# A change to a kernel

A Trainium2 kernel in raw Bass. Each change is traced through the code before it is run; then its result is given, and at the end why.

## The inputs

From the reference program:

~~~python
kernel_name = 'mk_adj_ffn_d1_adj_r2_8a59fe'
~~~

The reference program's inputs, by name, type and shape:

~~~text
x: float32 [8, 2048, 128]
adj: float32 [2048, 2048]
L0_gnn_W: float32 [128, 128]
L0_ffn_router_w: float32 [8, 128]
L0_ffn_w1: float32 [8, 128, 128]
L0_ffn_b1: float32 [8, 128]
L0_ffn_w2: float32 [8, 128, 128]
L0_ffn_b2: float32 [8, 128]
~~~

## The kernel

This version passes the check below. Parts that the changes do not touch are left out, as marked.

~~~python
import concourse.bass as bass
from concourse import mybir
from contextlib import ExitStack
FP32 = mybir.dt.float32
FP32R = mybir.dt.float32r
ALU = mybir.AluOpType
ACT = mybir.ActivationFunctionType
AX = mybir.AxisListType
P = 128
class Plan:
    pass
def wait(eng, semaphore, n):
    if not isinstance(n, int) or n > 0:
        eng.wait_ge(semaphore, n)
def block(m, k):
    return 16 * k + m if k < 8 else 16 * m + k - 120
def gnn_moe_kernel(nc, x, adj, gnn_w, router_w, w1, b1, w2, b2, out):
    B, N, D = x.shape
    E = router_w.shape[0]
    MB = N // P
    CW = 512
    Q = CW // P
    U = 2 * MB
    v = Plan()
    v.x, v.adj, v.gnn_w, v.router_w, v.w1, v.b1, v.w2, v.b2, v.out = x, adj, gnn_w, router_w, w1, b1, w2, b2, out
    v.B, v.N, v.D, v.E, v.MB, v.CW, v.Q, v.U = B, N, D, E, MB, CW, Q, U
    v.EPS = 1e-5
    assert D == P and MB == 16 and B == 2 * Q and E == 8
    v.s_dram = nc.dram_tensor("s_scratch", (MB, P, 2, MB, P), FP32, kind="Internal").ap()
    v.z_dram = nc.dram_tensor("z_scratch", (U, P, 2, CW), FP32, kind="Internal").ap()
    v.c_dram = nc.dram_tensor("c_scratch", (U, 3 * E, CW), FP32, kind="Internal").ap()
    v.res_dram = nc.dram_tensor("res_scratch", (U, P, CW), FP32, kind="Internal").ap()
    v.x_units = x.rearrange("(h q) (n p) f -> h n p q f", q=Q, p=P)
    v.out_units = out.rearrange("(h q) (n p) f -> h n p q f", q=Q, p=P)
    ctx = ExitStack()
    with ctx:
        limit = nc.sbuf_usable_end
        cursor = [nc.sbuf_base]
        def sb(name, shape, dt, at=None):
            c = cursor if at is None else at
            size = 4
            for n in shape[1:]:
                size *= n
            c[0] = (c[0] + 63) // 64 * 64
            t = nc.alloc_sbuf_tensor_at(name, shape, dt, offset=c[0])
            c[0] += size
            return t
        def sem(name):
            return ctx.enter_context(nc.semaphore(name))
        v.banks = [ctx.enter_context(nc.psum_tensor(f"bank{i}", [P, 512], FP32)) for i in range(8)]
        v.ident = sb("ident", [P, P], FP32)
        v.one_col = sb("one_col", [P, 1], FP32)
        v.neg_half = sb("neg_half", [P, MB], FP32)
        v.rev_iota = sb("rev_iota", [P, MB, E], FP32)
        v.gnn_w_sb = sb("gnn_w_sb", [P, P], FP32)
        v.mean_of = sb("mean_of", [P, P], FP32)
        v.rwt_sb = sb("rwt_sb", [P, E], FP32)
        v.b1_sb = sb("b1_sb", [P, E], FP32)
        v.d_inv = sb("d_inv", [P, MB], FP32)
        v.d_out = sb("d_out", [P, MB], FP32)
        v.deg_neg = sb("deg_neg", [P, MB], FP32)
        cursor[0] = (cursor[0] + 63) // 64 * 64
        tri_at = cursor[0]
        v.s_tri = sb("s_tri", [P, 136, P], FP32)
        v.y1 = [sb(f"y1_{m}", [P, 2, CW], FP32R, [tri_at + (128 - 8 * m) * P * 4]) for m in range(MB)]
        v.y1_whole = [sb(f"y1_whole{m}", [P, CW], FP32, [tri_at + (128 - 8 * m + 4) * P * 4]) for m in range(MB)]
        y0_at = cursor[0]
        v.y0_hi = sb("y0_hi", [P, MB, CW], FP32R)
        lo_at = cursor[0]
        v.y0_lo = sb("y0_lo", [P, MB, CW], FP32R)
        v.hw0 = sb("hw0", [P, MB, CW], FP32, [lo_at])
        stage_at = [0, 0]
        v.stage = [None, None]
        for i in range(2):
            stage_at[i] = cursor[0]
            v.stage[i] = sb(f"stage{i}", [P, 2, MB, P], FP32R)
        misc = cursor[0]
        v.low, v.up = [None] * 3, [None] * 3
        ends = [0, 0, 0]
        for i, start in enumerate((y0_at, misc, stage_at[1])):
            at = [start]
            v.low[i] = sb(f"low{i}", [P, N], FP32, at)
            v.up[i] = sb(f"up{i}", [P, MB - 1, P], FP32, at)
            ends[i] = at[0]
        assert ends[0] <= y0_at + (MB // 2) * CW * 4 and ends[2] <= stage_at[1] + 2 * N * 4
        setup_at = [ends[1]]
# ... lines 87 to 92 stand in the diff
        at = [setup_at[0]]
        v.x_raw = [sb(f"x_raw{i}", [P, Q, P], FP32, at) for i in range(2)]
        early = [stage_at[0]]
        v.x_raw += [sb(f"x_raw{i}", [P, Q, P], FP32, early) for i in (2, 3)]
        v.x_t = [sb(f"x_t{i}", [P, CW], FP32, at) for i in range(2)]
        v.x_stats = sb("x_stats", [P, Q, 6], FP32, at)
        v.x_mv = sb("x_mv", [P, Q, 3], FP32, at)
        v.x_var = sb("x_var", [P, U, Q], FP32, at)
        v.x_rstd = sb("x_rstd", [P, U, Q], FP32, at)
        v.y_scale = sb("y_scale", [P, MB, Q], FP32, at)
        assert at[0] <= limit, at
        late = at[0]
        at = [misc]
        v.x_res = sb("x_res", [P, Q, P], FP32, at)
        v.x1 = sb("x1", [P, Q, P], FP32, at)
        v.z = sb("z", [P, Q, P], FP32, at)
        v.res = sb("res", [P, Q, P], FP32, at)
        v.z_t = sb("z_t", [P, CW], FP32, at)
        v.z_hl = sb("z_hl", [P, 2, CW], FP32R, at)
        v.stats = sb("stats", [P, Q, 6], FP32, at)
        v.mv = sb("mv", [P, Q, 2], FP32, at)
        v.var_eps = sb("var_eps", [P, Q], FP32, at)
        v.rstd = sb("rstd", [P, Q], FP32, at)
        T = v.T = 4 * Q
        v.logits = sb("logits", [P, T, E], FP32, at)
        assert at[0] <= setup_at[0], at
        at = [at[0]]
        v.same = sb("same", [P, T, E], FP32, at)
        v.key = sb("key", [P, T, E], FP32, at)
        v.is_1st = sb("is_1st", [P, T, E], FP32, at)
        v.others = sb("others", [P, T, E], FP32, at)
        v.is_2nd = sb("is_2nd", [P, T, E], FP32, at)
        v.shifted = sb("shifted", [P, T, E], FP32, at)
        v.expo = sb("expo", [P, T, E], FP32, at)
        v.picked = sb("picked", [P, T, E], FP32, at)
        v.top = sb("top", [P, T], FP32, at)
        v.top_key = sb("top_key", [P, T], FP32, at)
        v.sum_all = sb("sum_all", [P, T], FP32, at)
        v.sum_top = sb("sum_top", [P, T], FP32, at)
        v.guarded = sb("guarded", [P, T], FP32, at)
        v.inv_top = sb("inv_top", [P, T], FP32, at)
        v.gate_parts = sb("gate_parts", [P, T, 32], FP32, at)
        assert at[0] <= setup_at[0], (at, setup_at)
        at = [late]
        v.gate_x = sb("gate_x", [P, T, 32], FP32, at)
        assert at[0] <= limit, (at, limit)
        at = [y0_at]
        v.w1_hi = sb("w1_hi", [P, E, P], FP32R, at)
        v.w1_lo = sb("w1_lo", [P, E, P], FP32R, at)
        v.w2_hi = sb("w2_hi", [P, E, P], FP32R, at)
        v.w2_lo = sb("w2_lo", [P, E, P], FP32R, at)
        v.w_raw = sb("w_raw", [P, 2, E, P], FP32, at)
        v.b2_raw = sb("b2_raw", [2 * E, P], FP32, at)
        v.b2_lo = sb("b2_lo", [E, P], FP32R, at)
        v.b2_parts = sb("b2_parts", [P, P], FP32R, at)
        v.z_e = [sb(f"z_e{i}", [P, 2, CW], FP32R, at) for i in range(2)]
        v.c_parts = [sb(f"c_parts{i}", [P, CW], FP32R, at) for i in range(2)]
        v.r_e = [sb(f"r_e{i}", [P, CW], FP32, at) for i in range(2)]
        v.o_t = sb("o_t", [P, CW], FP32, at)
        v.fin = [sb(f"fin{i}", [P, CW], FP32, at) for i in range(2)]
        v.c_all = [sb("c_all0", [P, E, CW], FP32, at), sb("c_all1", [P, E, CW], FP32, [stage_at[1]])]
        assert at[0] <= stage_at[0], at
        R = v.R = 4
        at = [tri_at]
        v.act_h = [sb(f"act_h{i}", [P, CW], FP32, at) for i in range(R)]
        v.gated = [sb(f"gated{i}", [P, CW], FP32, at) for i in range(R)]
        v.g_hi = [sb(f"g_hi{i}", [P, CW], FP32R, at) for i in range(R)]
        v.g_lo = [sb(f"g_lo{i}", [P, CW], FP32R, at) for i in range(R)]
        assert at[0] <= y0_at, at
        setup, graph, experts = setup_stage(nc, sem, v), graph_stage(nc, sem, v), expert_stage(nc, sem, v)
        with nc.Block() as block_:
            @block_.sync
            def _(sp):
                setup.sync(sp)
                graph.sync(sp)
                experts.sync(sp)
            @block_.gpsimd
            def _(pool):
                setup.gpsimd(pool)
                graph.gpsimd(pool)
# ... lines 173 to 188 left out
def project_program(nc, sem, v):
    Q, CW, MB = v.Q, v.CW, v.MB
    ps_x, ps_p = v.banks[4], [v.banks[5] if k % 2 or k >= v.MB else v.banks[3] for k in range(v.U)]
    pr = Plan()
# ... lines 193 to 195 left out
    pr.x_mv_done = x_mv_done = sem("x_mv_done")
# ... lines 197 to 199 left out
    pr.xt_turned = xt_turned = sem("xt_turned")
    pr.xt_copied = xt_copied = sem("xt_copied")
    hw_done = sem("hw_done")
    pr.hw_kept = hw_kept = sem("hw_kept")
# ... lines 204 to 207 left out
    pr.y1_lo_done = y1_lo_done = sem("y1_lo_done")
# ... lines 209 to 226 left out
    def statistics(dve, k):
# ... lines 228 to 232 left out
        for q in range(Q):
            last = dve.bn_aggr(out=v.x_mv[:, q, 0:2], in_=v.x_stats[:, q, :])
        last.then_inc(x_mv_done, 1)
        dve.wait_ge(x_mv_done, k + 1)
        dve.tensor_reduce(out=v.x_var[:, k, :], in_=v.x_mv[:, :, 1:3], axis=AX.X, op=ALU.add).then_inc(x_var_done, 1)
# ... lines 238 to 259 left out
    def turn_x(pe, k):
        pe.wait_ge(x_in[slot(k)], loads_until(k))
        wait(pe, xt_copied, k)
        for q in range(Q):
            last = pe.transpose(ps_x[:, q * P:(q + 1) * P], v.x_raw[slot(k)][:, q, :], v.ident[:, :])
        last.then_inc(xt_turned, 1)
    def copy_x(act, k):
        act.wait_ge(xt_turned, k + 1)
        wait(act, hw_done, k - 1)
        act.activation(v.x_t[k % 2][:, :], ps_x[:, :], ACT.Copy).then_inc(xt_copied, 1)
    def project(pe, k):
        pe.wait_ge(xt_copied, k + 1)
# ... lines 272 to 279 left out
        for q in range(Q):
            last = pe.matmul(ps_p[k][:, q * P:(q + 1) * P], v.x_t[k % 2][:, q * P:(q + 1) * P], v.gnn_w_sb[:, :],
                             start=True, stop=True)
        last.then_inc(hw_done, 1)
    def keep(act, k):
# ... lines 285 to 288 left out
        else:
            act.wait_ge(x_rstd_done, k + 1)
            for q in range(Q):
                last = act.activation(v.hw0[:, m, q * P:(q + 1) * P], ps_p[k][:, q * P:(q + 1) * P], ACT.Identity,
                                      scale=v.x_rstd[:, k, q:q + 1])
            last.then_inc(hw_kept, 1)
# ... lines 295 to 312 left out
        dve.tensor_tensor(out=v.y1[m][:, 1, :], in0=v.y1_whole[m][:, :],
                          in1=v.y1[m][:, 0, :].bitcast(FP32), op=ALU.subtract).then_inc(y1_lo_done, 1)
    pr.load, pr.average_w, pr.centre_w, pr.statistics, pr.invert = load, average_w, centre_w, statistics, invert
    pr.scale_kept, pr.scale_by_d, pr.turn_x, pr.copy_x, pr.project = scale_kept, scale_by_d, turn_x, copy_x, project
    pr.keep, pr.scale, pr.high, pr.low, pr.wait_scaled = keep, scale, high, low, wait_scaled
    return pr
def stage_program(nc, sem, v):
    MB, Q = v.MB, v.Q
    ps_t = [v.banks[2], v.banks[3]]
    st = Plan()
    diag_done = sem("diag_done")
    st.s_turned = s_turned = sem("s_turned")
    st.hi_made = hi_made = sem("hi_made")
    st.lo_made = lo_made = sem("lo_made")
    st.acc_done = sem("acc_done")
    st.stage_out = [sem(f"stage_out{i}") for i in range(2)]
    def column(u):
        return MB - 1 - u
    def n_groups(u):
        return (column(u) + Q - 1) // Q
    st.groups_before = [sum(n_groups(i) for i in range(u)) for u in range(MB + 1)]
    st.ops_before = [u + st.groups_before[u] for u in range(MB + 1)]
    ops_with = [st.ops_before[u] + 2 + g for u in range(MB) for g in range(n_groups(u))]
    def direct(u):
        n = column(u)
        if n < 8:
            return v.s_tri[:, 17 * n:16 * n + 16, :]
        return v.s_tri[:, 17 * n - 120:16 * 15 + n - 120 + 1:16, :]
    def diagonal(dve, u):
        n = column(u)
        dve.wait_ge(v.deg_step, v.deg_steps_until(n))
        b = block(n, n)
        dve.scalar_tensor_tensor(out=v.s_tri[:, b, :], in0=v.ident[:, :], scalar=v.deg_neg[:, n:n + 1],
                                 in1=v.s_tri[:, b, :], op0=ALU.mult, op1=ALU.add).then_inc(diag_done, 1)
    def high_direct(act, u):
        n = column(u)
        act.wait_ge(diag_done, u + 1)
        if u == 1:
            act.wait_ge(v.summed, v.all_groups)
        wait(act, st.acc_done, u - 1)
        wait(act, st.stage_out[u % 2], 16 * (u // 2))
        act.activation(v.stage[u % 2][:, 0, n:MB, :], direct(u), ACT.Copy).then_inc(hi_made, 1)
    def low_direct(dve, u):
        n = column(u)
        dve.wait_ge(hi_made, st.ops_before[u] + 1)
        dve.tensor_tensor(out=v.stage[u % 2][:, 1, n:MB, :], in0=direct(u),
                          in1=v.stage[u % 2][:, 0, n:MB, :].bitcast(FP32), op=ALU.subtract).then_inc(lo_made, 1)
    def turn_group(pe, u, g):
        n, G = column(u), st.groups_before[u] + g
        if G >= 2:
            pe.wait_ge(lo_made, ops_with[G - 2])
        for m in range(Q * g, min(Q * g + Q, n)):
            i = m - Q * g
            last = pe.transpose(ps_t[G % 2][:, i * P:(i + 1) * P], v.s_tri[:, block(n, m), :], v.ident[:, :])
        last.then_inc(s_turned, 1)
    def high_group(act, u, g):
        n, G = column(u), st.groups_before[u] + g
        a, b = Q * g, min(Q * g + Q, n)
        act.wait_ge(s_turned, G + 1)
        act.activation(v.stage[u % 2][:, 0, a:b, :].rearrange("p m f -> p (m f)"), ps_t[G % 2][:, 0:(b - a) * P],
                       ACT.Copy).then_inc(hi_made, 1)
    def low_group(dve, u, g):
        n, G = column(u), st.groups_before[u] + g
        a, b = Q * g, min(Q * g + Q, n)
        dve.wait_ge(hi_made, ops_with[G])
        dve.tensor_tensor(out=v.stage[u % 2][:, 1, a:b, :].rearrange("p m f -> p (m f)"),
                          in0=ps_t[G % 2][:, 0:(b - a) * P],
                          in1=v.stage[u % 2][:, 0, a:b, :].rearrange("p m f -> p (m f)").bitcast(FP32),
                          op=ALU.subtract).then_inc(lo_made, 1)
    st.n_groups, st.diagonal, st.high_direct, st.low_direct = n_groups, diagonal, high_direct, low_direct
    st.turn_group, st.high_group, st.low_group = turn_group, high_group, low_group
    return st
def setup_stage(nc, sem, v):
    E, MB, CW, Q, N = v.E, v.MB, v.CW, v.Q, v.N
    low, up, s_tri, ident = v.low, v.up, v.s_tri, v.ident
    low_in = [sem(f"low_in{i}") for i in range(9)]
    up_in = [sem(f"up_in{i}") for i in range(9)]
    consts_made = sem("consts_made")
    turned = sem("turned")
    summed = v.summed = sem("summed")
# ... lines 393 to 398 stand in the diff
    d_out_made = v.d_out_made = sem("d_out_made")
    y_hi_done = sem("y_hi_done")
    y_lo_done = v.y_lo_done = sem("y_lo_done")
    small_in = v.small_in = sem("small_in")
    v.small_loads = 3
    ROWS = list(range(MB - 1, -1, -1))
    SET = [r % 3 if r < 8 else 3 + (r - 8) % 6 for r in range(MB)]
    HALVES = [(2, 0), (2, 1), (0, 0), (0, 1), (1, 0), (1, 1)]
    FREED_BY = [None, None, None, 0, 1, 2, 3, 4, 5, 5, 6, 6, 7, 7, 8, 9]
    low = low + [v.low[i][:, h * N // 2:(h + 1) * N // 2] for i, h in HALVES]
# ... lines 409 to 422 stand in the diff
    v.all_groups = first_group[MB]
    def until_row(j):
# ... lines 425 to 432 stand in the diff
        return range(job_first[r], job_first[r + 1]) if 0 <= r < MB else range(0)
    def row_part(j, a, b):
        if a < 8:
            return s_tri[:, 16 * a + j:16 * (b - 1) + j + 1:16, :]
        return s_tri[:, 16 * j + a - 120:16 * j + b - 120, :]
    def sync(sp):
        for r, j in enumerate(ROWS):
            s = SET[r]
            for k in jobs(r):
                pr.load(sp, k)
            if r >= 3:
                sp.wait_ge(summed, first_group[FREED_BY[r] + 1])
            sp.dma_start(low[s][:, 0:(j + 1) * P], v.adj[j * P:(j + 1) * P, 0:(j + 1) * P]).then_inc(low_in[s], 16)
            if j:
                sp.dma_start(up[s][:, 0:j, :],
                             v.adj[0:j * P, j * P:(j + 1) * P].rearrange("(i p) n -> p i n", p=P)).then_inc(up_in[s], 16)
    def gpsimd(pool):
        pool.memset(ident[:, :], 0.0).then_inc(consts_made, 1)
        pool.memset(v.one_col[:, :], 1.0).then_inc(consts_made, 1)
        pool.memset(v.mean_of[:, :], 1.0 / P).then_inc(consts_made, 1)
        pool.memset(v.neg_half[:, :], -0.5).then_inc(consts_made, 1)
        pool.memset(v.col_sum[:, MB - 1, :], 0.0).then_inc(consts_made, 1)
        for e in range(E):
            pool.memset(v.rev_iota[:, :, e:e + 1], float(E - e)).then_inc(consts_made, 1)
        pool.wait_ge(consts_made, 5 + E)
        pool.affine_select(out=ident[:, :], in_=ident[:, :], compare_op=ALU.not_equal, fill=1.0,
                           base=0, pattern=[[-1, P]], channel_multiplier=1).then_inc(consts_made, 1)
        def add_columns(j):
            pool.wait_ge(relued, until_row(j))
            wait(pool, col_added, 14 - j)
            for a, b in ((0, min(j, 8)), (8, j)):
                if b > a:
                    into, row = v.col_sum[:, a:b, :], row_part(j, a, b)
                    if j == MB - 2:
                        last = pool.tensor_copy(into, row)
                    else:
                        last = pool.tensor_tensor(out=into, in0=into, in1=row, op=ALU.add)
# ... lines 470 to 476 stand in the diff
            if r < 4:
                pr.invert(pool, jobs(r))
# ... lines 479 to 485 stand in the diff
            if r == 10:
                root(0)
            if r == 14:
                root(1)
        root(2)
    def scalar(act):
        act.dma_start(v.gnn_w_sb[:, :], v.gnn_w).then_inc(small_in, 16)
        with nc.allow_non_contiguous_dma(reason="small transposed constants"):
            act.dma_start(v.rwt_sb[:, :], v.router_w.rearrange("e d -> d e")).then_inc(small_in, 16)
            act.dma_start(v.b1_sb[:, :], v.b1.rearrange("e h -> h e")).then_inc(small_in, 16)
        def relu(r, j, g):
            n = first_group[r] + g
            act.wait_ge(summed, n + 1)
            row = row_part(j, Q * g, min(Q * g + Q, j + 1))
            act.activation(row, row, ACT.Relu, accum_out=v.deg_low[:, j, g:g + 1]).then_inc(relued, 1)
        def y_high(m):
            act.wait_ge(d_ready, part_of(m) + 1)
            pr.wait_scaled(act, MB - 1 - m)
            if m < 8:
                act.wait_ge(summed, first_group[12])
            act.activation(v.y0_hi[:, m, :], v.hw0[:, m, :], ACT.Identity,
                           scale=v.d_inv[:, m:m + 1]).then_inc(y_hi_done, 1)
        act.wait_ge(zeroed, 1)
        for r, j in enumerate(ROWS):
            for k in jobs(r):
                pr.copy_x(act, k)
            for g in range(n_groups(j)):
                relu(r, j, g)
# ... lines 514 to 535 stand in the diff
    def tensor(pe):
        pe.wait_ge(consts_made, 6 + E)
        def turn(r, j, g):
            n = first_group[r] + g
            s = SET[r]
            if g == 0:
                same = [i for i in range(r + 1) if SET[i] == s]
                pe.wait_ge(low_in[s], 16 * len(same))
                if j:
                    pe.wait_ge(up_in[s], 16 * len([i for i in same if ROWS[i]]))
            if n >= 3:
                pe.wait_ge(summed, n - 2)
            for k in range(Q * g, min(Q * g + Q, j + 1)):
                src = up[s][:, k, :] if k < j else low[s][:, j * P:(j + 1) * P]
                i = k - Q * g
                last = pe.transpose(ps_a[n % 3][:, i * P:(i + 1) * P], src, ident[:, :])
# ... lines 552 to 571 stand in the diff
            for k in jobs(r):
                pr.turn_x(pe, k)
                if k:
# ... lines 575 to 596 stand in the diff
            s = SET[r]
            dve.wait_ge(turned, n + 1)
            a, b = Q * g, min(Q * g + Q, j + 1)
            dve.tensor_tensor(out=row_part(j, a, b),
                              in0=ps_a[n % 3][:, 0:(b - a) * P].rearrange("p (a f) -> p a f", f=P),
                              in1=low[s][:, a * P:b * P].rearrange("p (a f) -> p a f", f=P),
# ... lines 603 to 614 stand in the diff
            dve.scalar_tensor_tensor(out=v.deg_safe[:, a:b], in0=v.deg_raw[:, a:b], scalar=0.5, in1=v.deg_none[:, a:b],
                                     op0=ALU.mult, op1=ALU.add).then_inc(deg_step, 1)
            dve.wait_ge(deg_step, first + 4)
            dve.tensor_scalar(v.deg_neg[:, a:b], v.deg_safe[:, a:b], -2.0, None, ALU.mult).then_inc(deg_step, 1)
        def outward():
            dve.wait_ge(d_ready, len(PARTS))
            dve.tensor_scalar(v.d_out[:, :], v.d_inv[:, :], -0.5, None, ALU.mult).then_inc(d_out_made, 1)
        def y_low(m):
            dve.wait_ge(y_hi_done, MB - m)
            dve.scalar_tensor_tensor(out=v.y0_lo[:, m, :], in0=v.hw0[:, m, :], scalar=v.d_inv[:, m:m + 1],
                                     in1=v.y0_hi[:, m, :].bitcast(FP32), op0=ALU.mult,
                                     op1=ALU.subtract).then_inc(y_lo_done, 1)
        pr.centre_w(dve)
        for r, j in enumerate(ROWS):
            for k in jobs(r):
                pr.statistics(dve, k)
            for g in range(n_groups(j)):
                add(r, j, g)
# ... lines 633 to 654 stand in the diff
                st.low_group(dve, 1, SECOND_AT.index(m))
            if m == 3:
                outward()
    stage = Plan()
    stage.sync, stage.gpsimd, stage.tensor, stage.scalar, stage.vector = sync, gpsimd, tensor, scalar, vector
    return stage
def graph_stage(nc, sem, v):
    B, E, MB, CW, Q, U, T = v.B, v.E, v.MB, v.CW, v.Q, v.U, v.T
    ident, pr, st = v.ident, v.pr, v.st
    acc = [v.banks[0], v.banks[1]]
    ps_z, ps_r = v.banks[6], v.banks[7]
    acc_done = st.acc_done
    stage_in = [sem(f"stage_in{i}") for i in range(2)]
    evicted = sem("evicted")
    x_res_in = sem("x_res_in")
    x1_done = sem("x1_done")
    mv_done = sem("mv_done")
    var_done = sem("var_done")
    rstd_done = sem("rstd_done")
    z_done = sem("z_done")
    res_done = sem("res_done")
    zt_done = sem("zt_done")
    z_t_done = sem("z_t_done")
    z_hi_done = sem("z_hi_done")
    z_lo_done = sem("z_lo_done")
    logits_done = sem("logits_done")
    logits_copied = sem("logits_copied")
    route_step = sem("route_step")
    shift_done = sem("shift_done")
    exp_done = sem("exp_done")
    gate_done = sem("gate_done")
    gate_turned = sem("gate_turned")
    pad_made = sem("pad_made")
    res_out = [sem(f"res_out{h}") for h in range(2)]
    z_out = [sem(f"z_out{h}") for h in range(2)]
    gate_out = [sem(f"gate_out{h}") for h in range(2)]
    gate_last = sem("gate_last")
    v.acc_done = acc_done
    v.half_stores = [[(res_out[h], 16 * MB), (z_out[h], 16 * MB), (gate_out[h], 64 * MB - 256 * h)]
                     for h in range(2)]
    v.half_stores[1].append((gate_last, 256))
    STEPS_A, STEPS_B = 11, 6
    STEPS = STEPS_A + STEPS_B
    def half(u):
        return u // MB
    def node_block(u):
        return MB - 1 - u if u < MB else u - MB
    def unit(u):
        return MB * half(u) + node_block(u)
    def jobs(u):
        return [MB + 2 * (u - 8), MB + 2 * (u - 8) + 1] if 8 <= u < MB else []
    def store_gates(eng, batch):
        eng.wait_ge(gate_turned, batch + 1)
        for u in range(4 * batch, 4 * batch + 4):
            rows = v.c_dram[unit(u)].rearrange("e (q g t) -> g e q t", q=Q, g=4)
            for g in range(4):
                eng.dma_start(rows[g], v.gate_x[32 * g:32 * g + 3 * E, Q * (u % 4):Q * (u % 4) + Q, :]).then_inc(
                    gate_last if batch == U // 4 - 1 else gate_out[half(u)], 16)
    def landed(eng, sems, u):
        if u > MB:
            eng.wait_ge(sems[1], 16 * (u - MB))
        elif u > 0:
            eng.wait_ge(sems[0], 16 * u)
    def sync(sp):
        def store_stage(u):
            sp.wait_ge(st.lo_made, st.ops_before[u + 1])
            sp.dma_start(v.s_dram[node_block(u)], v.stage[u % 2][:, :, :, :].bitcast(FP32)).then_inc(st.stage_out[u % 2], 16)
        def load_stage(n):
            s = (n + 1) % 2
            sp.wait_ge(acc_done, MB + n - 1)
            if n == 2:
                for i in range(2):
                    sp.wait_ge(st.stage_out[i], 16 * 7)
            sp.dma_start(v.stage[s][:, :, :, :].bitcast(FP32), v.s_dram[n]).then_inc(stage_in[s], 16)
        def load_x(u):
            wait(sp, x1_done, u)
            sp.dma_start(v.x_res[:, :, :], v.x_units[half(u), node_block(u)]).then_inc(x_res_in, 16)
        def store_unit(u):
            sp.wait_ge(res_done, u + 1)
            sp.dma_start(v.res_dram[unit(u)], v.res[:, :, :].rearrange("p q f -> p (q f)")).then_inc(res_out[half(u)], 16)
# ... lines 735 to 739 left out
        for u in range(U):
# ... lines 741 to 745 left out
            for k in jobs(u + 1):
# ... lines 747 to 758 left out
    def tensor(pe):
        def turn_z(u):
            pe.wait_ge(z_done, u + 1)
            wait(pe, z_t_done, u)
            for q in range(Q):
                last = pe.transpose(ps_z[:, q * P:(q + 1) * P], v.z[:, q, :], ident[:, :])
            last.then_inc(zt_done, 1)
        def route(u):
            pe.wait_ge(z_t_done, u + 1)
            wait(pe, logits_copied, u)
            for q in range(Q):
                last = pe.matmul(ps_r[:, q * E:(q + 1) * E], v.z_t[:, q * P:(q + 1) * P], v.rwt_sb[:, :],
                                 start=True, stop=True)
            last.then_inc(logits_done, 1)
        def between(u, i):
            ks = jobs(u)
# ... lines 775 to 794 left out
        pe.wait_ge(v.relued, v.all_groups)
        for u in range(U):
# ... lines 797 to 808 left out
            for i, m in enumerate(order):
# ... lines 810 to 817 left out
                last = pe.matmul(out[:, :], s_lo, y_hi, start=False, stop=(i == MB - 1))
                if i == MB - 1:
                    last.then_inc(acc_done, 1)
                between(u, i + 1)
        v.tail_tensor = {5: [(turn_z, U - 1)], 7: [(route, U - 1)]}
    def scalar(act):
# ... lines 824 to 847 left out
        for u in range(U):
            ahead = u + 1 < MB
            ks = jobs(u)
# ... lines 851 to 869 left out
    def gpsimd(pool):
        def finish_unit(u):
# ... lines 872 to 876 left out
            for q in range(Q):
                last = pool.tensor_scalar(v.z[:, q, :], v.x1[:, q, :], v.mv[:, q, 0:1], v.rstd[:, q:q + 1],
                                          ALU.subtract, ALU.mult)
            last.then_inc(z_done, 1)
            pool.wait_ge(z_done, u + 1)
            landed(pool, res_out, u)
            pool.tensor_tensor(out=v.res[:, :, :], in0=v.x1[:, :, :], in1=v.z[:, :, :], op=ALU.add).then_inc(res_done, 1)
        pool.wait_ge(v.summed, v.all_groups)
        pool.memset(v.gate_parts[:, :, 3 * E:], 0.0).then_inc(pad_made, 1)
        for u in range(U):
            if u:
                finish_unit(u - 1)
            if jobs(u + 1):
                pr.invert(pool, jobs(u + 1))
                for k in jobs(u + 1):
# ... lines 892 to 898 left out
    def vector(dve):
        def mid(u):
            dve.wait_ge(evicted, u + 1)
            dve.wait_ge(x_res_in, 16 * (u + 1))
            dve.tensor_tensor(out=v.x1[:, :, :], in0=v.x1[:, :, :], in1=v.x_res[:, :, :], op=ALU.add).then_inc(x1_done, 1)
# ... lines 904 to 908 left out
            for q in range(Q):
                last = dve.bn_aggr(out=v.mv[:, q, :], in_=v.stats[:, q, :])
            last.then_inc(mv_done, 1)
            dve.wait_ge(mv_done, u + 1)
            dve.tensor_scalar(v.var_eps[:, :], v.mv[:, :, 1], v.EPS, None, ALU.add).then_inc(var_done, 1)
# ... lines 914 to 923 left out
        def pick(batch):
            first = STEPS * batch
            dve.wait_ge(logits_copied, 4 * batch + 4)
            for n, (values, chosen) in enumerate(((v.logits, v.is_1st), (v.others, v.is_2nd))):
                k = first + 6 * n
                dve.tensor_reduce(out=v.top[:, :], in_=values[:, :, :], axis=AX.X, op=ALU.max).then_inc(route_step, 1)
# ... lines 930 to 940 left out
                dve.tensor_reduce(out=v.top_key[:, :], in_=v.key[:, :, :], axis=AX.X, op=ALU.max).then_inc(route_step, 1)
# ... lines 942 to 945 left out
                if n == 0:
                    dve.scalar_tensor_tensor(out=v.others[:, :, :], in0=chosen[:, :, :], scalar=-3.0e38, in1=values[:, :, :],
                                             op0=ALU.mult, op1=ALU.add).then_inc(route_step, 1)
                    dve.wait_ge(route_step, k + 6)
        def weigh(batch):
            first = STEPS * batch + STEPS_A
            dve.tensor_tensor(out=v.same[:, :, :], in0=v.is_1st[:, :, :], in1=v.is_2nd[:, :, :],
                              op=ALU.add).then_inc(route_step, 1)
            dve.wait_ge(exp_done, batch + 1)
            dve.tensor_reduce(out=v.sum_all[:, :], in_=v.expo[:, :, :], axis=AX.X, op=ALU.add)
            dve.wait_ge(route_step, first + 1)
            dve.tensor_tensor(out=v.picked[:, :, :], in0=v.expo[:, :, :], in1=v.same[:, :, :],
                              op=ALU.mult).then_inc(route_step, 1)
            dve.wait_ge(route_step, first + 2)
            dve.tensor_reduce(out=v.sum_top[:, :], in_=v.picked[:, :, :], axis=AX.X, op=ALU.add).then_inc(route_step, 1)
            dve.wait_ge(route_step, first + 3)
            dve.scalar_tensor_tensor(out=v.guarded[:, :], in0=v.sum_all[:, :], scalar=1e-12, in1=v.sum_top[:, :],
                                     op0=ALU.mult, op1=ALU.max).then_inc(route_step, 1)
            dve.wait_ge(route_step, first + 4)
            dve.reciprocal(v.inv_top[:, :], v.guarded[:, :]).then_inc(route_step, 1)
            dve.wait_ge(route_step, first + 5)
# ... lines 967 to 969 left out
            dve.wait_ge(route_step, first + 6)
# ... lines 971 to 981 left out
        for u in range(U):
            ahead = u + 1 < MB
            ks = jobs(u)
# ... lines 985 to 999 left out
            for k in jobs(u + 1):
# ... lines 1001 to 1014 left out
def expert_stage(nc, sem, v):
    E, MB, CW, Q, U, R = v.E, v.MB, v.CW, v.Q, v.U, v.R
    ps_h = [v.banks[2], v.banks[3]]
    ps_o = [v.banks[0], v.banks[1]]
    ps_t = v.banks[5]
# ... lines 1020 to 1074 left out
    def load_unit(sp, h, s, u):
# ... lines 1076 to 1081 left out
        for half in range(2):
            first = half * E // 2
            wait(sp, gated_done, E * (u - 2) + first + E // 2 if not known else 0)
            sp.dma_start(v.c_all[s][:, first:first + E // 2, :],
                         unit_gates[:, first:first + E // 2, :].rearrange(
# ... lines 1087 to 1125 left out
    def tensor(pe):
# ... lines 1127 to 1147 left out
        def turn_out(u):
            pe.wait_ge(ot_copied, u + 1)
            wait(pe, fin_done, u)
            for q in range(Q):
                last = pe.transpose(ps_t[:, q * P:(q + 1) * P], v.o_t[:, q * P:(q + 1) * P], v.ident[:, :])
            last.then_inc(o_turned, 1)
# ... lines 1154 to 1203 left out
    def vector(dve):
# ... lines 1205 to 1216 left out
        def finish(u, s):
# ... lines 1218 to 1220 left out
            dve.tensor_tensor(out=v.fin[s][:, :], in0=ps_t[:, :], in1=v.r_e[s][:, :], op=ALU.add).then_inc(fin_done, 1)
# ... lines 1222 to 1254 left out
~~~

## The check

Each version is built for the chip and then run in the instruction-level simulator with its race detector on. The run must end, and the outputs must be finite and agree with the reference within bounds. A version can fail by a data race, a semaphore race, a deadlock, NaN or inf, wrong values, a read of memory that it has not written, or a refusal by the build. The simulator fills memory that was never written with NaN and refuses most reads of bytes that still belong to an earlier tile.

## Change 1, to the kernel above

~~~diff
--- before.py
+++ after.py
@@ -87,6 +87,7 @@
         v.col_sum = sb("col_sum", [P, MB, P], FP32, setup_at)
         v.deg_low = sb("deg_low", [P, MB, Q], FP32, setup_at)
         v.deg_row = sb("deg_row", [P, MB], FP32, setup_at)
+        v.deg_col = sb("deg_col", [P, MB], FP32, setup_at)
         v.deg_raw = sb("deg_raw", [P, MB], FP32, setup_at)
         v.deg_none = sb("deg_none", [P, MB], FP32, setup_at)
         v.deg_safe = sb("deg_safe", [P, MB], FP32, setup_at)
@@ -393,6 +394,7 @@
     relued = v.relued = sem("relued")
     col_added = sem("col_added")
     col_done = sem("col_done")
+    row_done = sem("row_done")
     zeroed = sem("zeroed")
     deg_step = v.deg_step = sem("deg_step")
     d_ready = v.d_ready = sem("d_ready")
@@ -409,14 +411,14 @@
     up = up + [v.up[i][:, h * MB // 2:h * MB // 2 + MB // 2 - 1, :] for i, h in HALVES]
     PARTS = [(8, 16), (3, 8), (0, 3)]
     STEPS = 5
-    LAST = 5
-    EARLY_AT = ((15, 14), (13, 12))
-    EARLY = 4
+    LAST = 9
+    EARLY_AT = ((15, 14), (13, 12), (11, 10))
     SECOND_AT = (7, 5, 3, 0)
-    JOBS = [2, 2, 2, 2, 1, 1, 1, 1, 1, 1, 1, 1, 0, 0, 0, 0]
+    JOBS = [2, 2, 2, 2, 2, 2, 1, 1, 1, 1, 0, 0, 0, 0, 0, 0]
     job_first = [sum(JOBS[:r]) for r in range(MB + 1)]
     ps_a = [v.banks[0], v.banks[1], v.banks[6]]
-    ps_d = [v.banks[2], v.banks[7], v.banks[4]]
+    ps_d = v.banks[2]
+    ps_k = [v.banks[4 if k < 3 else 7][:, k * LAST:(k + 1) * LAST] for k in range(8)]
     def n_groups(j):
         return j // Q + 1
     first_group = [sum(n_groups(j) for j in ROWS[:r]) for r in range(MB + 1)]
@@ -425,8 +427,9 @@
         return first_group[MB - j]
     def part_of(n):
         return [a <= n < b for a, b in PARTS].index(True)
-    v.deg_steps_until = lambda n: STEPS * part_of(n) + 5
-    v.deg_steps = STEPS * len(PARTS)
+    first_step = [0, STEPS, 2 * STEPS + 1]
+    ROW_SUMS = [0, 9, 13]
+    v.deg_steps_until = lambda n: first_step[part_of(n)] + STEPS + (part_of(n) > 0)
     pr = v.pr = project_program(nc, sem, v)
     st = v.st = stage_program(nc, sem, v)
     def jobs(r):
@@ -470,7 +473,7 @@
             last.then_inc(col_added, 1)
         def root(p):
             a, b = PARTS[p]
-            pool.wait_ge(deg_step, STEPS * p + 4)
+            pool.wait_ge(deg_step, first_step[p] + 4 + (p > 0))
             pool.tensor_tensor(out=v.d_inv[:, a:b], in0=v.deg_safe[:, a:b], in1=v.neg_half[:, a:b],
                                op=ALU.pow).then_inc(d_ready, 1)
         for r, j in enumerate(ROWS):
@@ -479,7 +482,7 @@
             for k in jobs(r - 1):
                 if k < pr.KEPT_RAW:
                     pr.scale_kept(pool, k)
-            if 4 <= r < 12:
+            if r >= 4 and jobs(r):
                 pr.invert(pool, jobs(r))
             if LAST <= j <= MB - 2:
                 add_columns(j)
@@ -514,22 +517,23 @@
             for k in jobs(r):
                 if k:
                     pr.keep(act, k - 1)
-            if r == 12:
+            if r == 10:
                 pr.keep(act, MB - 1)
+            if r == 11:
                 act.wait_ge(pr.xt_turned, MB)
                 act.wait_ge(pr.x_mv_done, MB)
                 st.high_direct(act, 0)
                 for g in range(2):
                     st.high_group(act, 0, g)
-            if r == 13:
+            if r == 12:
                 for g in range(2, 4):
                     st.high_group(act, 0, g)
-            if r >= 14:
-                for m in EARLY_AT[r - 14]:
+            if r >= 13:
+                for m in EARLY_AT[r - 13]:
                     y_high(m)
-        for m in range(MB - 1 - EARLY, -1, -1):
+        for m in range(9, -1, -1):
             y_high(m)
-            if m == 10:
+            if m == 9:
                 st.high_direct(act, 1)
             if m in SECOND_AT:
                 st.high_group(act, 1, SECOND_AT.index(m))
@@ -552,20 +556,22 @@
             last.then_inc(turned, 1)
         def column_sum(k):
             pe.wait_ge(relued, until_row(MB - 1))
-            if part_of(k) == 2:
-                pe.wait_ge(pr.xt_copied, MB)
-            out = ps_d[part_of(k)][:, k:k + 1]
+            if k in (7, 2):
+                pe.wait_ge(zeroed, 3 if k == 7 else 4)
+            out = ps_d[:, k:k + 1] if k >= 8 else ps_k[k][:, 0:1]
             if k < MB - 1:
                 last = pe.matmul(out, s_tri[:, block(MB - 1, k), :], v.one_col[:, :], start=True, stop=(k == MB - 2))
             if k <= MB - 3:
                 pe.wait_ge(col_added, 14 - max(k, LAST - 1))
             if k != MB - 2:
-                last = pe.matmul(out, v.col_sum[:, k, :], v.one_col[:, :], start=(k == MB - 1), stop=(k >= LAST - 1))
-            for j in range(LAST - 1, k, -1):
-                if j == k + 1:
-                    pe.wait_ge(relued, until_row(j))
-                last = pe.matmul(out, s_tri[:, block(j, k), :], v.one_col[:, :], start=False, stop=(j == k + 1))
+                last = pe.matmul(out, v.col_sum[:, k, :], v.one_col[:, :], start=(k == MB - 1), stop=True)
             last.then_inc(col_done, 1)
+        def row_sums(j, a, b):
+            pe.wait_ge(relued, until_row(j))
+            for k in range(a, min(j, b)):
+                last = pe.matmul(ps_k[k][:, LAST - j:LAST - j + 1], s_tri[:, block(j, k), :], v.one_col[:, :],
+                                 start=True, stop=True)
+            last.then_inc(row_done, 1)
         pe.wait_ge(small_in, 16 * v.small_loads)
         pr.average_w(pe)
         for r, j in enumerate(ROWS):
@@ -575,22 +581,33 @@
                     pr.project(pe, k - 1)
             for g in range(n_groups(j)):
                 turn(r, j, g)
-            if j + 2 < MB:
+            if j + 2 >= 8 and j + 2 < MB:
                 column_sum(j + 2)
-            if r == 12:
+            if r in (8, 9, 10, 11):
+                for k in (7 - 2 * (r - 8), 6 - 2 * (r - 8)):
+                    column_sum(k)
+            if 4 <= j + 2 < LAST:
+                row_sums(j + 2, 3, 8)
+            if r == 11:
+                for i in (8, 7, 6):
+                    row_sums(i, 0, 3)
+            if r >= 12:
+                row_sums(j + 2, 0, 3)
+            if r == 10:
                 pr.project(pe, MB - 1)
+            if r == 11:
                 pe.wait_ge(deg_step, 2)
                 pe.wait_ge(pr.hw_kept, MB - 1)
                 for g in range(2):
                     st.turn_group(pe, 0, g)
-            if r == 13:
+            if r == 12:
                 for g in range(2, 4):
                     st.turn_group(pe, 0, g)
-        column_sum(1)
-        column_sum(0)
+        row_sums(1, 0, 3)
     def vector(dve):
         dve.memset(v.deg_low[:, :, :], 0.0).then_inc(zeroed, 1)
         dve.memset(v.x_mv[:, :, 2:3], v.EPS).then_inc(zeroed, 1)
+        dve.memset(v.banks[7][:, 3 * LAST:8 * LAST], 0.0).then_inc(zeroed, 1)
         dve.wait_ge(zeroed, 2)
         def add(r, j, g):
             n = first_group[r] + g
@@ -603,12 +620,20 @@
                               op=ALU.add).then_inc(summed, 1)
         def degrees(p):
             a, b = PARTS[p]
-            first = STEPS * p
+            first = first_step[p]
             dve.wait_ge(relued, until_row(a))
             dve.tensor_reduce(out=v.deg_row[:, a:b], in_=v.deg_low[:, a:b, :], axis=AX.X, op=ALU.add).then_inc(deg_step, 1)
             dve.wait_ge(deg_step, first + 1)
             dve.wait_ge(col_done, MB - a)
-            dve.tensor_tensor(out=v.deg_raw[:, a:b], in0=ps_d[p][:, a:b], in1=v.deg_row[:, a:b], op=ALU.add).then_inc(deg_step, 1)
+            if p == 0:
+                dve.tensor_tensor(out=v.deg_raw[:, a:b], in0=ps_d[:, a:b], in1=v.deg_row[:, a:b], op=ALU.add).then_inc(deg_step, 1)
+            else:
+                dve.wait_ge(row_done, ROW_SUMS[p])
+                dve.tensor_reduce(out=v.deg_col[:, a:b], in_=v.banks[7 if p == 1 else 4][:, a * LAST:b * LAST].rearrange(
+                    "p (k i) -> p k i", i=LAST), axis=AX.X, op=ALU.add).then_inc(deg_step, 1)
+                first += 1
+                dve.wait_ge(deg_step, first + 1)
+                dve.tensor_tensor(out=v.deg_raw[:, a:b], in0=v.deg_col[:, a:b], in1=v.deg_row[:, a:b], op=ALU.add).then_inc(deg_step, 1)
             dve.wait_ge(deg_step, first + 2)
             dve.tensor_scalar(v.deg_none[:, a:b], v.deg_raw[:, a:b], 0.0, None, ALU.is_le).then_inc(deg_step, 1)
             dve.wait_ge(deg_step, first + 3)
@@ -633,22 +658,25 @@
             if r == 10:
                 degrees(0)
                 st.diagonal(dve, 0)
-            if r == 12:
+            if r == 10:
+                dve.wait_ge(pr.xt_copied, MB)
+                dve.memset(v.banks[4][:, 0:3 * LAST], 0.0).then_inc(zeroed, 1)
+            if r == 11:
                 st.low_direct(dve, 0)
                 for g in range(2):
                     st.low_group(dve, 0, g)
-            if r == 13:
+            if r == 12:
                 for g in range(2, 4):
                     st.low_group(dve, 0, g)
-            if r == 15:
+            if r == 14:
                 degrees(1)
             if r >= 14:
                 for m in EARLY_AT[r - 14]:
                     y_low(m)
         degrees(2)
-        for m in range(MB - 1 - EARLY, -1, -1):
+        for m in range(11, -1, -1):
             y_low(m)
-            if m == 10:
+            if m == 9:
                 st.diagonal(dve, 1)
                 st.low_direct(dve, 1)
             if m in SECOND_AT:
~~~

### Trace

1. Inventory, in diff order.
- `deg_col`: 64 bytes in the setup area. `row_done`: new semaphore.
- `LAST` 5→9, `EARLY` removed, three `EARLY_AT` pairs. `JOBS` is 2 for r=0..5, 1 for r=6..9.
- `ps_d` becomes bank 2 only. `ps_k[k]`: nine columns each, bank 4 for k<3, bank 7 for k=3..7.
- `first_step` [0,5,11], `ROW_SUMS` [0,9,13]. `v.deg_steps` removed.
- Pool: `root` threshold, invert guard.
- ACT: `keep(15)` at r=10, stage 0 at r=11/12, `y_high` from r=13, stage 1 at m=9.
- PE: `column_sum` shortened and reordered, `row_sums` added, `project(15)` at r=10, stage turns at r=11/12.
- DVE: memsets of banks 7 and 4, a reduce in `degrees`, the same shifts.

2. Space. Persistent constants are about 2496 bytes, `s_tri` 69632, y0 pair 65536, stages 32768, set 1 15872, setup with `deg_col` 8768, x buffers about 9664, `gate_x` 2048: about 206784 against roughly 212992 less the base. The added 64 bytes is small, so space is not a fault.

3. Are all terms of each degree summed once? `add_columns` runs for j=14..9, six `col_added` increments. `column_sum(k)` for k<8 adds block(15,k) and `col_sum[k]` (rows 14..9) and waits for 14-8=6. k=8 waits 6 and k=9 waits 5, which covers rows 14..10. The j=9 add writes 0:9 and leaves column 9 alone. Rows 8..k+1 must come from `row_sums`.
- k in 3..7: j+2=17-r is 8,7,6,5,4 at r=9..13. Row 8 gives k=3..7, row 4 gives k=3. Complete.
- k<3: rows 8,7,6 at r=11, rows 5,4,3,2 at r=12..15, then row 1. Complete.
Column index `LAST - j` is 1..8; column 0 is the column sum.

4. Columns with j<=k are never written by `row_sums`. Bank 7 memset covers 27:72, and `degrees(1)` reduces `3*9:8*9`, the same range. Bank 4 memset covers 0:27, and `degrees(2)` reduces 0:27. Every byte read is written.

5. Do `start=True` matmuls in a shared bank damage sums? By the Trainium skill's PSUM page, the first-matmul flag clears bits, not data. `column_sum(k)` puts its start and its accumulate next to each other on PE with only a wait between; each row sum is one complete matmul. No open group is cut, and memset zeros in other columns stay.

6. Order of the memsets. Bank 7 memset is the third `zeroed` increment; `column_sum(7)` is the first PE writer printed there and waits for 3. Bank 4 memset waits `xt_copied` 16, so all setup transposes in bank 4 are turned and copied; `column_sum(2)` waits `zeroed` 4 and later bank-4 writers follow it on PE. All four increments are DVE's in order, so waits for 1 and 2 keep their meaning. Which bank `average_w` uses stands in left-out lines.

7. `col_done` counts. PE order: 15..9 at r=2..8 gives 7, then k=7 (8), k=6 (9), and only at r=9 k=8 (10). `degrees(0)` waits for `MB - a` = 8, which column 7 can meet before column 8 is summed. Does that let DVE read column 8 early? `degrees(0)` runs at DVE r=10 after `add(10,...)`, and that waits `turned` for transposes that PE issues in r=10, behind `column_sum(8)` of r=9. The skill's TensorE page says matmuls complete in program order, so the `turned` wait covers column 8. The count is weak but the read is ordered. The next bank-2 writer is `turn_group` at r=11, which waits `deg_step` 2, the increment of the read itself.
For part 1 the wait is 13: after 10 come 5,4 (12), 3 (13). Correct. Part 2 waits 16, all.

8. `row_done` counts. r=9:1, r=10:2, r=11: row 6 →3, then 8,7,6 →6; r=12: 7,8; r=13: (4,3,8) is 9, (4,0,3) is 10; r=14: 11; r=15: 12; last 13. `ROW_SUMS` 9 and 13 match. After 9 nothing more is written to bank 7 in setup, so DVE's read does not meet a PE write. Bank 4 is likewise quiet after 13; printed `jobs(u)` start graph transposes at u>=8, after accumulation that needs `y0` scaled from `degrees(2)`.

9. `deg_step`. Part 0: 1..5. Part 1: row 6, col 7, raw 8, none 9, safe 10, neg 11; `first` becomes 6, waits 7,8,9,10 fit. `root(1)` waits 5+5=10, the safe step. Part 2: 12..17, `root(2)` waits 16. `deg_steps_until` gives 5, 11, 17. The removed `v.deg_steps` has no printed user; left-out lines cannot be checked.

10. Deadlock around r=10. PE turns r=10 first, then `column_sum(3)`, `column_sum(2)` wait for DVE's bank-4 memset. DVE needs `turned` (issued), `relued` through row 8, `xt_copied` 16 (ACT r=9, the last job) and `deg_step` 5. None needs PE beyond that point. PE then projects 15; ACT `keep(15)` after its r=10 relus waits for it, and its `x_rstd` comes from pool r=9. Closed.

11. r=11: PE turns, sums, waits `deg_step` 2 and `hw_kept` 15 (`keep(14)` at ACT r=9), then turns groups 0,1. Bank 3's last project is k=14, so that wait covers it. ACT `high_direct(0)` needs `diag_done` 1 from DVE r=10; DVE `low_direct` follows. r=12 groups 2,3 need `lo_made` from DVE r=11. Stage 0's overlap with `x_raw` 2 and 3 is closed by `xt_turned` and `x_mv_done` 16.

12. y order. ACT emits 15,14 (r=13), 13,12 (r=14), 11,10 (r=15), 9..0: sixteen, descending. DVE's `y_low` 15,14 at r=14, 13,12 at r=15, then 11..0. `MB - m` matches. `y_high` 15..8 need `d_ready` 1 from r=10; m=7 needs 2, from `root(1)` fed at DVE r=14, which waits only row sums of PE r=13. ACT `high_direct(1)` after `y_high(9)` needs `diagonal(1)` after `y_low(9)`, which waits `y_hi_done` 7 and stands behind `degrees(2)`. No cycle. Sets 5 and 6 in the low half of `y0_hi` are freed by `summed` first_group[12], still waited for m<8.

13. Denser `JOBS`. The sum is 16. At r=4 pool inverts 8 and 9; ACT `keep(7)` precedes `keep(8)`, and the pool is not held by a keep that needs its own invert. The body of `load` and `slot` is left out, yet two jobs per row is the pattern of r=0..3.

14. Legality: DVE memset and fp32 reduce on PSUM are allowed, one PSUM input each; the new matmuls write one column. No engine rule is broken.

15. Weighing: no certain fault appears. The riskiest access is the `ps_d` column 8 read under `col_done` 8; it is closed by the `turned` wait in `add(10,...)`. Remaining doubt lies in left-out users of banks 4 and 7 and `v.deg_steps`. The forecast is a pass.

Verdict before the run: it passes the check (chance of passing: 83 in 100).

### Result

The version passed the check.

## Why change 1 passed

A near version failed with a data race:

~~~text
PsumBankConflict: PSUM bank conflict (core 0): DVE READ(bank7) and the earlier PE WRITE(bank7) both use PSUM bank 7, partitions 0-31, and nothing orders them: the earlier instruction is PE instruction #345 and engine DVE is only synchronized with PE instructions through #339.
Prior Instruction I-2019 :  PE Matmult out=[dt.float32@bank7_set+16:[[512, 128], [1, 1]]] in=[dt.float32@one_col_50_set:[[1, 128], [1, 1]], dt.float32@s_tri_60_set+2304:[[17408, 128], [1, 128]]] start_tensor_calc=True stop_tensor_calc=True tile_size=(128, 128) tile_position=(0, 0)  update:S[row_done]++1
[cut]
~~~

From that version to this one:

~~~diff
--- before.py
+++ after.py
@@ -419,5 +419,5 @@
     ps_a = [v.banks[0], v.banks[1], v.banks[6]]
     ps_d = v.banks[2]
-    ps_k = v.banks[7][:, 0:8 * LAST].rearrange("p (k i) -> p k i", i=LAST)
+    ps_k = [v.banks[4 if k < 3 else 7][:, k * LAST:(k + 1) * LAST] for k in range(8)]
     def n_groups(j):
         return j // Q + 1
@@ -429,4 +429,5 @@
         return [a <= n < b for a, b in PARTS].index(True)
     first_step = [0, STEPS, 2 * STEPS + 1]
+    ROW_SUMS = [0, 9, 13]
     v.deg_steps_until = lambda n: first_step[part_of(n)] + STEPS + (part_of(n) > 0)
     pr = v.pr = project_program(nc, sem, v)
@@ -556,7 +557,7 @@
         def column_sum(k):
             pe.wait_ge(relued, until_row(MB - 1))
-            if k == 7:
-                pe.wait_ge(zeroed, 3)
-            out = ps_d[:, k:k + 1] if k >= 8 else ps_k[:, k, 0:1]
+            if k in (7, 2):
+                pe.wait_ge(zeroed, 3 if k == 7 else 4)
+            out = ps_d[:, k:k + 1] if k >= 8 else ps_k[k][:, 0:1]
             if k < MB - 1:
                 last = pe.matmul(out, s_tri[:, block(MB - 1, k), :], v.one_col[:, :], start=True, stop=(k == MB - 2))
@@ -566,8 +567,8 @@
                 last = pe.matmul(out, v.col_sum[:, k, :], v.one_col[:, :], start=(k == MB - 1), stop=True)
             last.then_inc(col_done, 1)
-        def row_sums(j):
+        def row_sums(j, a, b):
             pe.wait_ge(relued, until_row(j))
-            for k in range(min(j, 8)):
-                last = pe.matmul(ps_k[:, k, LAST - j:LAST - j + 1], s_tri[:, block(j, k), :], v.one_col[:, :],
+            for k in range(a, min(j, b)):
+                last = pe.matmul(ps_k[k][:, LAST - j:LAST - j + 1], s_tri[:, block(j, k), :], v.one_col[:, :],
                                  start=True, stop=True)
             last.then_inc(row_done, 1)
@@ -586,6 +587,11 @@
                 for k in (7 - 2 * (r - 8), 6 - 2 * (r - 8)):
                     column_sum(k)
-            if 1 <= j + 2 < LAST:
-                row_sums(j + 2)
+            if 4 <= j + 2 < LAST:
+                row_sums(j + 2, 3, 8)
+            if r == 11:
+                for i in (8, 7, 6):
+                    row_sums(i, 0, 3)
+            if r >= 12:
+                row_sums(j + 2, 0, 3)
             if r == 10:
                 pr.project(pe, MB - 1)
@@ -598,9 +604,9 @@
                 for g in range(2, 4):
                     st.turn_group(pe, 0, g)
-        row_sums(1)
+        row_sums(1, 0, 3)
     def vector(dve):
         dve.memset(v.deg_low[:, :, :], 0.0).then_inc(zeroed, 1)
         dve.memset(v.x_mv[:, :, 2:3], v.EPS).then_inc(zeroed, 1)
-        dve.memset(v.banks[7][:, 0:8 * LAST], 0.0).then_inc(zeroed, 1)
+        dve.memset(v.banks[7][:, 3 * LAST:8 * LAST], 0.0).then_inc(zeroed, 1)
         dve.wait_ge(zeroed, 2)
         def add(r, j, g):
@@ -623,6 +629,7 @@
                 dve.tensor_tensor(out=v.deg_raw[:, a:b], in0=ps_d[:, a:b], in1=v.deg_row[:, a:b], op=ALU.add).then_inc(deg_step, 1)
             else:
-                dve.wait_ge(row_done, LAST - 1 - a)
-                dve.tensor_reduce(out=v.deg_col[:, a:b], in_=ps_k[:, a:b, :], axis=AX.X, op=ALU.add).then_inc(deg_step, 1)
+                dve.wait_ge(row_done, ROW_SUMS[p])
+                dve.tensor_reduce(out=v.deg_col[:, a:b], in_=v.banks[7 if p == 1 else 4][:, a * LAST:b * LAST].rearrange(
+                    "p (k i) -> p k i", i=LAST), axis=AX.X, op=ALU.add).then_inc(deg_step, 1)
                 first += 1
                 dve.wait_ge(deg_step, first + 1)
@@ -652,4 +659,7 @@
                 degrees(0)
                 st.diagonal(dve, 0)
+            if r == 10:
+                dve.wait_ge(pr.xt_copied, MB)
+                dve.memset(v.banks[4][:, 0:3 * LAST], 0.0).then_inc(zeroed, 1)
             if r == 11:
                 st.low_direct(dve, 0)
~~~

The riskiest place is the `tensor_reduce` of `degrees(1)`, which reads bank 7 while PE still has row sums to issue. It holds because columns k < 3 sit in bank 4, by `ps_k = [v.banks[4 if k < 3 else 7]...`. The last bank-7 write is then `row_sums(4, 3, 8)`, the ninth `row_done`, and `ROW_SUMS = [0, 9, 13]` waits for exactly that.

In the near version every column lay in bank 7 and `degrees(1)` waited `LAST - 1 - a` = 5, which covers rows 8 to 4. Rows 3, 2 and 1 still went into the same bank. The message names such a write: `bank7_set+16` is column 1·9 + 7, so k=1 and j=2, and `s_tri_60_set+2304` is block 18 = `block(2, 1)`. That is the last matmul of `row_sums(2)`. The DVE read is likely the reduce of `degrees(1)`, since `degrees(2)` waited for all eight rows.

The columns read and written were disjoint. The rule is per bank: the message says both "use PSUM bank 7" and "nothing orders them", and the Trainium skill's PSUM page counts by bank and quadrant.

Bank 4 is safe too. Its memset waits `xt_copied` 16, `column_sum(2)` waits `zeroed` 4, and `degrees(2)` waits `row_done` 13.

The trace in hindsight. The forecast was right. Step 8 decided it: nine `row_done` increments end the bank-7 writes, thirteen end those in bank 4. Step 15 ranked the column 8 read in bank 2 as riskiest, but the near run broke at bank 7.

Step 10 is false in "`column_sum(3)`, `column_sum(2)` wait for DVE's bank-4 memset": `if k in (7, 2)` makes only `column_sum(2)` wait for it. Step 12 is false in "which waits only row sums of PE r=13": `degrees(1)` also waits `relued` and `col_done` 13. Neither changes the result.

Steps 6, 9 and 13 left open the left-out lines on `average_w`, `v.deg_steps` and `load`. The pass settles these for the simulator; a chip was not run.

To carry over. When partial sums move into separate columns of one PSUM bank and another engine reads some of them early, check that its wait covers every write to that bank that is not otherwise ordered with the read, not just the columns read.
